# A change to a kernel

A Trainium2 kernel in raw Bass. Each change is traced through the code before it is run; then its result is given, and at the end why.

## The inputs

From the reference program:

~~~python
kernel_name = 'mk_xattn_ffn_d1_seqx_r2_27e98e'
~~~

The reference program's inputs, by name, type and shape:

~~~text
x: float32 [1, 4096, 512]
ctx_1024: float32 [1, 3202, 512]
L0_xattn_Wq: float32 [512, 512]
L0_xattn_bq: float32 [512]
L0_xattn_Wk: float32 [512, 512]
L0_xattn_bk: float32 [512]
L0_xattn_Wv: float32 [512, 512]
L0_xattn_bv: float32 [512]
L0_xattn_Wo: float32 [512, 512]
L0_xattn_bo: float32 [512]
L0_ffn_W_experts: float32 [8, 512, 512]
L0_ffn_b_experts: float32 [8, 512]
L0_ffn_W_router: float32 [8, 512]
L0_ffn_b_router: float32 [8]
~~~

## The kernel

This version passes the check below. Parts that the changes do not touch are left out, as marked.

~~~python
from contextlib import ExitStack
import concourse.bass as bass
from concourse import mybir
F32 = mybir.dt.float32
F32R = mybir.dt.float32r
U32 = mybir.dt.uint32
ROW = 516
RSTD_AT, SHIFT_AT, MIX_AT = 512, 513, 514
I32 = mybir.dt.int32
ALU = mybir.AluOpType
ACT = mybir.ActivationFunctionType
AX = mybir.AxisListType
ds = bass.ds
P = 128
CH = 512
EPS = 1e-5
HEADS, DH = 16, 32
HG = P // DH
WIDEST = 30.0
SLACK = 1.02
S_RING = 3
# ... lines 22 to 24 left out
REST_PAIR = 36
REST_AT = 22
REST_KEYS_AT = 9
# ... lines 28 to 34 stand in the diff
    S = ctxT.shape[1]
    KT = D // P
    NG = HEADS // HG
    NC = L // CH
    NSC = -(-S // CH)
    NT = -(-S // P)
    SP_ = NT * P
    LAST = S - (NT - 1) * P
    NE = br.shape[0]
    SCALE = float(DH) ** -0.5
    TPC = CH // P
    def dram(name, shape, dt):
        return nc.dram_tensor(name, shape, dt, kind="Internal").ap()
    kh_d = dram("kh_scratch", [P, NG, SP_], F32)
    kl_d = dram("kl_scratch", [P, NG, SP_], F32)
    v_d = dram("v_scratch", [P, NT, D], F32)
    qh_d = dram("qh_scratch", [P, NG, L], F32)
    ql_d = dram("ql_scratch", [P, NG, L], F32)
    shift_d = dram("shift_scratch", [HG, NG, L], F32)
    o_d = dram("o_scratch", [HEADS, P, KT, 2 * P], F32)
    table = dram("token_rows", [L, 2 * ROW], F32)
    ctx = ExitStack()
    with ctx:
        def sb(name, shape, dt, where=None):
            return (where or ctx).enter_context(nc.sbuf_tensor(name, shape, dt))
        def sem(name):
            return ctx.enter_context(nc.semaphore(name))
        psum = ctx.enter_context(nc.psum_tensor("psum", [P, 8, CH], F32))
        ident = sb("ident", [P, P], F32)
        ident_ready = sem("ident_ready")
        unbounded = sb("unbounded", [1, 1], I32)
        until_slots = ExitStack()
        q_st = [until_slots.enter_context(nc.sbuf_tensor("q_st0", [P, HG, CH], F32R, side="right"))]
        q_in = [sem(f"q_in{b}") for b in range(2)]
# ... lines 69 to 71 left out
        wr = sb("wr", [P, KT, NE], F32)
        bo_pair = sb("bo_pair", [P, D + P], F32R)
        br_all = sb("br_all", [P, NE], F32)
        small_in = sem("small_in")
        wo_in = sem("wo_in")
# ... lines 77 to 81 left out
        last = last_results(sb, sem, dram, shared_rows, o_d, o_stored)
        q_st.append(until_slots.enter_context(nc.sbuf_tensor("q_st1", [P, HG, CH], F32R, side="right")))
# ... lines 84 to 87 left out
        table_filled = sem("table_filled")
        attention(nc, ExitStack(), sb, sem, psum, unbounded, locals())
# ... lines 90 to 96 stand in the diff
            return sb0(name, shape, dt, mem)
        w_raw = [sb(f"w_raw_{n}", [P, KT, D], F32) for n in "kvq"]
# ... lines 99 to 116 left out
        squares = sb("squares", [P, NG, CH], F32R)
        of_head = sb("of_head", [P, NG, P], F32R)
        k_norms = sb("k_norms", [P, NSC], F32)
        q_norms = sb("q_norms", [P, NC], F32)
        k_norm = sb("k_norm", [P, 1], F32)
# ... lines 122 to 132 stand in the diff
        w_lo_ready = sem("w_lo_ready")
        wq_lo_ready = sem("wq_lo_ready")
# ... lines 135 to 156 left out
        x_lo = sem("x_lo")
        q_mm = sem("q_mm")
# ... lines 159 to 165 stand in the diff
        k_summed = sem("k_summed")
        q_summed = sem("q_summed")
        k_searched = sem("k_searched")
# ... lines 169 to 179 stand in the diff
        places = TPC // per_place
        pairs = (NSC - 1) // 2
        assert NSC % 2 == 1 and NC % 2 == 0 and HG * NG * NC == P
        K_SUM_BANK, Q_SUM_BANK = 0, 3
        LN_STEPS = TPC + 5
        half = NG // 2
# ... lines 186 to 192 left out
        def ahead(c, n):
            return not isinstance(c, int) or c + n < NC
        with nc.Block() as block:
            @block.sync
            def _(sp):
# ... lines 198 to 254 left out
                next_x(NC - 1, 1)
                for c in range(NC - 4, NC):
# ... lines 257 to 266 stand in the diff
                    sp.wait_ge(q_stored[b], 32 * (NC // 2))
            @block.gpsimd
# ... lines 269 to 295 left out
            def _(act):
# ... lines 297 to 345 left out
                def q_chunk(c, b, i):
# ... lines 347 to 349 left out
                    q_split(c, b, i, range(half, NG - 1))
                    if ahead(c, 2):
# ... lines 352 to 361 stand in the diff
                    dve.wait_ge(w_hi_ready, n + 1)
# ... lines 363 to 383 left out
                for k in range(KT):
                    last = k == KT - 1
                    for wanted, now, ready in ((2 * k + 1, w_hi_ready, w_lo_ready), (2 * k + 2, c_hi, c_lo)):
                        dve.wait_ge(now if last else first_hi, 1 if last else wanted)
# ... lines 388 to 394 stand in the diff
                        dve.memset(of_head[h * DH:(h + 1) * DH, j, HG * j + h:HG * j + h + 1].bitcast(F32), 1.0).then_inc(selector, 1)
# ... lines 396 to 410 left out
                    def step(ins, wait=True):
                        n[0] += 1
                        ins.then_inc(ln_step, 1)
                        if wait:
                            dve.wait_ge(ln_step, base + n[0])
# ... lines 416 to 464 left out
                dve.wait_ge(q_searched, NC)
                dve.tensor_reduce(k_norm[:], k_norms[:], AX.X, ALU.max).then_inc(fold, 1)
                dve.tensor_reduce(q_norm[:], q_norms[:], AX.X, ALU.max).then_inc(fold, 1)
# ... lines 468 to 482 stand in the diff
                    terms = [(k, a, b) for k in range(KT) for a, b in ((0, 0), (0, 1), (1, 0))]
                    for q, (k, a, b) in enumerate(terms):
                        mm = pe.matmul(psum[0:m, bank, 0:n], lhs[a](k), rhs[b](k), start=q == 0, stop=q == len(terms) - 1)
                    return mm
                def sum_squares(c, bank, w, squared, summed):
                    pe.wait_ge(squared, (c + 1) * NG)
                    for j in range(NG):
                        mm = pe.matmul(psum[:, bank, 0:w], of_head[:, j, :], squares[:, j, 0:w], start=j == 0, stop=j == NG - 1)
# ... lines 491 to 507 left out
                for k in range(KT):
# ... lines 509 to 515 left out
                    for j in range(NG):
                        terms = ((w_hi, a_hi), (w_hi, a_lo), (w_lo, a_hi))
                        for n, (W, A) in enumerate(terms):
                            mm = pe.matmul(psum[:, j, :], W[0][:, k, j * P:(j + 1) * P], A[0][:, k, :],
                                           start=k == 0 and n == 0, stop=last and n == len(terms) - 1)
                        if last:
# ... lines 522 to 528 stand in the diff
                    v_products(i * 2 + 1, 1, CH)
                    k_products(i * 2 + 2, 0, w_next)
                with pe.Fori(0, pairs - 1) as i:
# ... lines 532 to 558 left out
                def q_chunk(c, b, i):
# ... lines 560 to 564 left out
                    q_products(c, b, range(half, NG))
                q_chunks(pe, q_chunk)
                pe.wait_ge(q_searched, NC - 1)
# ... lines 568 to 575 stand in the diff
    spread_inv = sb("spread_inv", [P, CH // DH], F32)
# ... lines 577 to 583 left out
    o_left = sem("o_left")
# ... lines 585 to 596 stand in the diff
    part = q_st[i % 2][:, 2:4].rearrange("p h n -> p (h n)").rearrange("p (a k r) -> p a k r", a=2, r=P)
    return part[:, 0], part[:, 1]
def load_attended(eng, g, head):
    eng.dma_start(attended(g["q_st"], head).bitcast(F32), g["o_d"][head].rearrange("p k (u r) -> p k u r", u=2)).then_inc(g["o_in"][head % 2], 16)
# ... lines 601 to 608 left out
    dve.tensor_tensor(lo, attended(g["q_st"], i // 2)[:, :, i % 2, :].bitcast(F32), hi.bitcast(F32), ALU.subtract).then_inc(g["attended_low"], 1)
def project_rows(pe, psum, g, i, bank):
    hi, lo = attended_parts(g["q_st"], i)
    NG, wo_hi, wo_lo = g["NG"], g["wo_hi"], g["wo_lo"]
    pe.wait_ge(g["attended_low"], i + 1)
    terms = [(j, A, W) for j in range(NG) for A, W in ((hi, wo_hi), (hi, wo_lo), (lo, wo_hi))]
    bo, picks = g["bo_pair"][:, 0:g["D"]], g["bo_pair"][:, g["D"]:]
    pe.matmul(psum[:, bank, :], picks, bo, start=True, stop=False)
    for t, (j, A, W) in enumerate(terms):
        mm = pe.matmul(psum[:, bank, :], A[:, j, :], W[:, j, :], start=False, stop=t == len(terms) - 1)
    mm.then_inc(g["wo_mm"], 1)
def store_result(eng, a, j, c):
    place = a["o_d"].rearrange("n (a d) k r -> n d a k r", d=DH)
    b, k = c % 2, c // 2
    for h in range(HG):
        eng.dma_start(place[ds(j * HG + h, 1), :, 2 * b:2 * b + 2, ds(k, 1), :].rearrange("o d a x r -> (o d) a (x r)"),
                      a["o_sb"][c % 2][h * DH:(h + 1) * DH, :].rearrange("p (a r) -> p a r", a=2)).then_inc(a["o_stored"], 16)
# ... lines 626 to 644 left out
def attention(nc, mem, sb0, sem, psum, unbounded, g):
    S, SP_, NG, NC, NT, LAST, SCALE, D = (g[n] for n in "S SP_ NG NC NT LAST SCALE D".split())
    kh_d, kl_d, v_d, qh_d, ql_d, shift_d = (g[n] for n in "kh_d kl_d v_d qh_d ql_d shift_d".split())
    NIT = NG * NC
    NT = NT - 1
# ... lines 650 to 659 stand in the diff
    STORES = HG * 16
# ... lines 661 to 672 stand in the diff
        rest_mask = sb("rest_mask", [REST_ROWS, P], F32)
        rest_probs = sb("rest_probs", [REST_ROWS, CH], F32)
        rest_split = sb("rest_split", [REST_ROWS, CH], F32R)
# ... lines 676 to 678 left out
        wo_raw = even_sums[1]
# ... lines 680 to 682 left out
        neg = sb("neg", [P, HG, TPC], F32R)
        cuts = [0, *PIECE_ENDS, NT]
        pieces = [(a, b - a) for a, b in zip(cuts, cuts[1:])]
# ... lines 686 to 692 stand in the diff
        rest_used = sem("rest_used")
        ma_k_in = sem("ma_k_in")
        ma_q_in = sem("ma_q_in")
        ma_mm = sem("ma_mm")
        ma_max = sem("ma_max")
# ... lines 698 to 700 left out
        q_in = g["q_in"]
        k_in = [sem(f"k_in{b}") for b in range(2)]
        v_in = [sem(f"v_in{b}") for b in range(2)]
        odd_summed = sem("odd_summed")
        s_ready = sem("s_ready")
        exp_done = sem("exp_done")
        pv_done = sem("pv_done")
        added = sem("added")
        sums_ready, sums_copied, o_final, o_left = (results[n] for n in "sums_ready sums_copied o_final o_left".split())
        small_in, wo_in, wo_hi_ready, wo_lo_ready, o_stored = (
            g[n] for n in "small_in wo_in wo_hi_ready wo_lo_ready o_stored".split())
# ... lines 712 to 720 stand in the diff
            return n + (n >= REST_PAIR)
        def pair(n):
            return divmod(n - (n > REST_PAIR), 2)
        adds = NT - 2
# ... lines 725 to 729 left out
        def arrivals(j, n):
# ... lines 731 to 749 stand in the diff
                def divide(it):
                    spread_sums(pool, results, it)
                    broadcast_inverses(pool, results, it)
                for it in range(NIT - 1):
                    divide(it)
                    if it == 1:
                        pool.wait_ge(bo_high_ready, 1)
# ... lines 757 to 762 stand in the diff
                        load_k(sp, j, 0, S, ma_k_in)
                        with sp.Fori(0, NC) as c:
                            sp.wait_ge(ma_mm, j * (NC * TPC * HG * 2) + c * (TPC * HG * 2))
                            load_queries(sp, g, 0, j * NC + c, ma_q_in)
                            sp.wait_ge(ma_neg, j * NC + c + 1)
                            for h in range(HG):
# ... lines 769 to 833 stand in the diff
                sp.wait_ge(g["table_filled"], 32)
# ... lines 835 to 847 left out
                def step(it):
                    first = isinstance(it, int) and it == 0
                    for n in range(NP):
                        if n == FETCH_AT and not first:
                            fetch(it - 1)
                        if n == SUMS_COPY_AT and not first:
                            copy_sums(it - 1)
                        if n == FIRST_HIGH_AT and it == NIT - 1:
                            split_attended_high(act, g, 0)
                        t, half = pair(n)
                        slot = n % S_RING
                        if first and n == NP // 3:
                            act.wait_ge(wo_in, 16 * (3 * HG + 1))
                            act.activation(wo_hi, wo_raw[:], ACT.Copy).then_inc(wo_hi_ready, 1)
                            act.wait_ge(rest_v_stage, 3)
                            act.activation(rest_v[:], rest_raw[:], ACT.Copy).then_inc(rest_v_stage, 1)
                        if it == 1 and n == NP // 3:
                            act.wait_ge(small_in, 48)
                            act.activation(bo_pair[:, 0:D], bo_raw[:], ACT.Copy).then_inc(bo_high_ready, 1)
                        if n == REST_PAIR + 2:
                            act.wait_ge(exp_done, it * NP + (REST_PAIR + 1))
                            if not first:
                                act.wait_ge(rest_used, it)
                            act.activation(rest_split[:], rest_probs[:], ACT.Copy).then_inc(rest_high, 1)
                        act.wait_ge(s_ready, it * NP + (n + 1))
                        if n == REST_PAIR:
                            if not first:
                                act.wait_ge(rest_ready, it)
                            nc.scalar.activation(rest_probs[:], psum[0:REST_ROWS, 2 * slot, :], ACT.Exp, scale=SCALE).then_inc(exp_done, 1)
                            continue
                        if half == 0:
                            if it * NT + t >= P_RING:
                                was, u = divmod(it * NT + t - P_RING, NT)
                                act.wait_ge(pv_done, was * NT + u + 1)
                                act.wait_ge(added, was * adds + add_of(u) + 1)
                        nc.scalar.activation(probs[:, p_slot(it, t), 2 * half:2 * half + 2, :],
                                             psum[:, 2 * slot:2 * slot + 2, :], ACT.Exp, scale=SCALE).then_inc(exp_done, 1)
# ... lines 885 to 889 left out
            def _(dve):
                dve.memset(rest_raw[:], 0.0).then_inc(filled, 1)
# ... lines 892 to 898 stand in the diff
                                      ident[o:o + REST, o:o + REST:2].unsqueeze(2).to_broadcast([REST, HG, DH]),
                                      ident[o:o + REST, o + 1:o + REST:2].unsqueeze(2).to_broadcast([REST, HG, DH]), ALU.add).then_inc(rest_v_stage, 1)
                dve.wait_ge(rest_v_stage, 2)
                dve.tensor_copy(rest_ones[:], rest_mask[:]).then_inc(rest_v_stage, 1)
                with dve.If(dve.value_load(unbounded[0:1, 0:1], min_val=0, max_val=1) == 1):
                    with dve.Fori(0, NIT) as it:
                        k = 0
                        for t in range(TPC):
                            for h in range(HG):
                                for half in range(2):
# ... lines 909 to 911 left out
                                    dve.tensor_reduce(mx[:, t, h, half:half + 1],
                                                      psum[:, 4 * half:8, :].rearrange("p b n -> p (b n)")[:, 0:w], AX.X, ALU.max).then_inc(ma_max, 1)
                        dve.wait_ge(ma_max, (it + 1) * (TPC * HG * 2))
                        dve.tensor_tensor(mxx[:], mx[:, :, :, 0].rearrange("p t h -> p h t"), mx[:, :, :, 1].rearrange("p t h -> p h t"),
                                          ALU.max).then_inc(ma_fold, 1)
# ... lines 917 to 925 stand in the diff
                    dve.wait_ge(exp_done, it * NP + place(t, 1) + 1)
# ... lines 927 to 930 left out
                    if k > 1:
                        dve.wait_ge(added, it * adds + k - 1)
                    a = probs[:, p_slot(it, k)] if k < 2 else into[:]
                    nc.vector.tensor_tensor(into[:], a, probs[:, p_slot(it, t)], ALU.add).then_inc(added, 1)
                def step(it):
# ... lines 936 to 947 stand in the diff
                                              rest_split[DH:DH + REST, :].bitcast(F32), ALU.subtract).then_inc(rest_ready, 1)
                        if k == REST_LOW_AT and it == 0:
                            dve.wait_ge(rest_v_stage, 4)
                            dve.tensor_tensor(rest_v[2 * DH:], rest_raw[2 * DH:], rest_v[2 * DH:].bitcast(F32), ALU.subtract).then_inc(rest_v_stage, 1)
                        add(it, k)
                        if it > 0:
                            if k == INVERT_AT:
                                invert_sums(dve, results, it - 1)
                            if k == NORMALISE_AT:
                                normalise(dve, results, it - 1)
                        if k == FIRST_LOW_AT and it == NIT - 1:
                            split_attended_low(dve, g, 0)
# ... lines 960 to 962 left out
                    step(it)
# ... lines 964 to 1018 stand in the diff
                        pe.wait_ge(rest_v_stage, 5)
                    nc.tensor.matmul(psum[:, O_BANK, :], rest_v[:, it // NC, :], rest_split[:], start=False, stop=False)
                    pe.wait_ge(sums_copied, it)
                    nc.tensor.matmul(psum[:, SUM_BANK, :], rest_ones[:], rest_split[:], start=True, stop=False).then_inc(rest_used, 1)
                def over_keys(bank, lhs, rhs, start, stop):
                    for h in range(HG):
                        mm = nc.tensor.matmul(psum[h * DH:(h + 1) * DH, bank, :], lhs(h), rhs(h), start=start, stop=stop)
# ... lines 1026 to 1036 left out
                def sum_odd(it):
                    pe.wait_ge(added, it * adds + last_odd_add + 1)
                    over_keys(SUM_BANK, lambda h: ones[:], lambda h: odd_sums[:, h, :], False, False).then_inc(odd_summed, 1)
# ... lines 1040 to 1055 stand in the diff
                        if t == ODD_SUMS_AT and it > 0:
# ... lines 1057 to 1064 stand in the diff
                sum_odd(NIT - 1)
                sum_even(NIT - 1)
def routed_experts(nc, sb, sem, psum, ident, g):
    L, D, KT, NE = (g[n] for n in "L D KT NE".split())
    NTL = L // P
    K = 2
    NS = (L + NE * (P - 1)) // P
    table = g["table"]
# ... lines 1073 to 1075 left out
    before = sb("picked_before", [P, NTL + 1, K, NE], F32R)
# ... lines 1077 to 1090 left out
def route_tokens(nc, mem, sb0, sem, psum, ident, g, h):
    D, KT, NG, NE = (g[n] for n in "D KT NG NE".split())
    x, WeT, wr, br_all = (g[n] for n in "x WeT wr br_all".split())
    small_in, results, psum_sums = g["small_in"], g["last"], psum[:, 7, :]
    LAST = (HEADS // HG) * (g["L"] // CH) - 1
    STORES = HG * 16
    NTL, K, table, we_hi, we_lo, picked, before, mix = (h[n] for n in "NTL K table we_hi we_lo picked before mix".split())
# ... lines 1098 to 1102 left out
    ROUTE, SHARE, SCALE, CHOOSE, COUNT, EXPS, WEIGHTS = 6, 7, 5, 8, 10, 10, 11
    STEPS = (NGR - 1) * G4 + WEIGHTS + 1
    WO_BANKS, T_BANK, PART_BANK, R_BANK = 4, 4, 6, 7
# ... lines 1106 to 1109 left out
        def sb(name, shape, dt):
            return sb0(name, shape, dt, mem)
        we_raw = [sb(f"we_raw{b}", [P, D], F32) for b in range(RING)]
        xb = [sb(f"xb{b}", [P, D], F32) for b in range(RING)]
        rows = [sb(f"rows{b}", [P, G4, ROW], F32) for b in range(2)]
# ... lines 1115 to 1119 left out
        fold = sb("fold", [P, NE], F32)
# ... lines 1121 to 1261 left out
                def step(ins):
                    n[0] += 1
                    ins.then_inc(chain, 1)
                    dve.wait_ge(chain, n[0])
# ... lines 1266 to 1417 left out
def mix_experts(nc, mem, sb0, sem, psum, ident, g, h):
    D, KT, NE, L, out = (g[n] for n in "D KT NE L out".split())
    NTL, K, NS, table, we_hi, we_lo, picked, before, mix = (h[n] for n in "NTL K NS table we_hi we_lo picked before mix".split())
# ... lines 1421 to 1428 left out
    RANK_BANK, COUNT_BANK, PLACE_BANK, T_BANK = 0, 1, 2, 4
# ... lines 1430 to 1435 left out
        def sb(name, shape, dt):
            return sb0(name, shape, dt, mem)
# ... lines 1438 to 1460 left out
        place = xs[0].rearrange("p (i k e) -> p i k e", k=K, e=NE)
# ... lines 1462 to 1574 left out
                def step(ins):
                    c[0] += 1
                    ins.then_inc(chain, 1)
                    dve.wait_ge(chain, c[0])
# ... lines 1579 to 1746 left out
~~~

## The check

Each version is built for the chip and then run in the instruction-level simulator with its race detector on. The run must end, and the outputs must be finite and agree with the reference within bounds. A version can fail by a data race, a semaphore race, a deadlock, NaN or inf, wrong values, a read of memory that it has not written, or a refusal by the build. The simulator fills memory that was never written with NaN and refuses most reads of bytes that still belong to an earlier tile.

## Change 1, to the kernel above

~~~diff
--- before.py
+++ after.py
@@ -28,7 +28,9 @@
 REST_LOW_AT = 17
 SUMS_COPY_AT, INVERT_AT, NORMALISE_AT = 16, 9, 13
 FIRST_HIGH_AT, FIRST_LOW_AT = 40, 21
-LEAD = 7
+AHEAD_TILES = 2
+SHIFT_PART = 2
+TERMS = ((0, 0), (0, 1), (1, 0))
 PIECE_ENDS = (1, 4, 7, 10, 13, 16, 19, 22)
 def build_program(nc, x, ctxT, Wq, bq, Wk, bk, Wv, bv, Wo, bo, WeT, be, WrT, br, out):
     L, D = x.shape
@@ -90,7 +92,7 @@
         routed_experts(nc, sb, sem, psum, ident, locals())
 def projections(nc, mem, sb0, sem, psum, ident, ident_ready, unbounded, g):
     L, D, S, KT, NG, NC, NSC, NT, LAST, TPC = (g[n] for n in "L D S KT NG NC NSC NT LAST TPC".split())
-    x, ctxT, kh_d, kl_d, v_d, qh_d, ql_d, shift_d, SCALE = (g[n] for n in "x ctxT kh_d kl_d v_d qh_d ql_d shift_d SCALE".split())
+    x, ctxT, kh_d, kl_d, v_d, qh_d, ql_d, SCALE = (g[n] for n in "x ctxT kh_d kl_d v_d qh_d ql_d SCALE".split())
     last_w = S - (NSC - 1) * CH
     with mem:
         def sb(name, shape, dt):
@@ -122,11 +124,7 @@
         q_norm = sb("q_norm", [P, 1], F32)
         norms = sb("norms", [P, 1], F32)
         widest = sb("widest", [1, 1], F32)
-        bound = sb("bound", [1, 1], F32)
         too_wide = sb("too_wide", [1, 1], F32)
-        ones_row = sb("ones_row", [1, P], F32)
-        neg_bound = sb("neg_bound", [1, CH], F32)
-        neg_rows = squares[:, 0, :]
         w_in = {n: sem(f"w_in_{'kvq'[n]}") for n in (1, 2)}
         bias_in = sem("bias_in")
         w_hi_ready = sem("w_hi_ready")
@@ -159,7 +157,6 @@
         q_hi = sem("q_hi")
         q_lo = sem("q_lo")
         q_stored = [sem(f"q_stored{b}") for b in range(2)]
-        shift_stored = sem("shift_stored")
         selector = sem("selector")
         k_squared = sem("k_squared")
         q_squared = sem("q_squared")
@@ -169,11 +166,6 @@
         q_searched = sem("q_searched")
         fold = sem("fold")
         norms_turned = sem("norms_turned")
-        widest_ready = sem("widest_ready")
-        bound_ready = sem("bound_ready")
-        neg_ready = sem("neg_bound_ready")
-        neg_spread = sem("neg_bound_spread")
-        neg_rows_ready = sem("neg_rows_ready")
         ctx_v = ctxT.rearrange("(k p) s -> p k s", p=P)
         x_v = x.rearrange("(u p s) d -> p s u d", p=P, s=HEADS)
         per_place = L // HEADS // P
@@ -257,10 +249,6 @@
                     store_q(c, c % 2)
                 sp.wait_ge(q_stored[0], 32)
                 load_queries(sp, g, 0, 0, g["q_in"][0])
-                sp.wait_ge(neg_rows_ready, 1)
-                sp.dma_start(shift_d.rearrange("g j (c n) -> (g j c) n", n=CH), neg_rows.bitcast(F32)).then_inc(shift_stored, 16)
-                sp.wait_ge(shift_stored, 16)
-                load_shift(sp, g, 0, 0, g["q_in"][0])
                 for b in range(2):
                     sp.wait_ge(k_stored[b], 32 * ((NSC + 1 - b) // 2))
                     sp.wait_ge(v_stored[b], 16 * ((NSC + 1 - b) // 2 + (1 - b)))
@@ -352,10 +340,6 @@
                         x_stats(c + 2)
                     q_split(c, b, i, range(NG - 1, NG))
                 q_chunks(act, q_chunk)
-                act.wait_ge(widest_ready, 1)
-                act.activation(bound[:], widest[:], ACT.Sqrt, scale=SLACK).then_inc(bound_ready, 1)
-                act.wait_ge(neg_spread, 1)
-                act.activation(neg_rows, psum[:, Q_SUM_BANK, :], ACT.Copy).then_inc(neg_rows_ready, 1)
             @block.vector
             def _(dve):
                 def w_low(n):
@@ -388,7 +372,6 @@
                         raw_k, hi_k, lo_k = (w_raw[0], w_hi[0], w_lo[0]) if ready is w_lo_ready else (raw[0], a_hi[0], a_lo[0])
                         dve.tensor_tensor(lo_k[:, k, :], raw_k[:, k, :], hi_k[:, k, :].bitcast(F32), ALU.subtract).then_inc(ready if last else first_lo, 1)
                 dve.memset(of_head[:].bitcast(F32), 0.0).then_inc(selector, 1)
-                dve.memset(ones_row[:], 1.0).then_inc(selector, 1)
                 dve.wait_ge(selector, 1)
                 for j in range(NG):
                     for h in range(HG):
@@ -468,15 +451,14 @@
                 dve.wait_ge(fold, 2)
                 dve.tensor_tensor(norms[:], k_norm[:], q_norm[:], ALU.mult).then_inc(fold, 1)
                 dve.wait_ge(norms_turned, 1)
-                dve.tensor_reduce(widest[:], psum[0:1, K_SUM_BANK, 0:P], AX.X, ALU.max).then_inc(widest_ready, 1)
-                dve.wait_ge(bound_ready, 1)
-                dve.tensor_scalar(neg_bound[:], ones_row[:, 0:1].to_broadcast([1, CH]), bound[:], -1.0, ALU.mult, ALU.mult).then_inc(neg_ready, 1)
-                dve.tensor_scalar(too_wide[:], bound[:], WIDEST / SCALE, None, ALU.is_le).then_inc(fold, 1)
+                dve.tensor_reduce(widest[:], psum[0:1, K_SUM_BANK, 0:P], AX.X, ALU.max).then_inc(fold, 1)
                 dve.wait_ge(fold, 4)
+                dve.tensor_scalar(too_wide[:], widest[:], (WIDEST / SCALE) ** 2 / SLACK, None, ALU.is_le).then_inc(fold, 1)
+                dve.wait_ge(fold, 5)
                 dve.tensor_scalar(too_wide[:], too_wide[:], -1.0, 1.0, ALU.mult, ALU.add).then_inc(fold, 1)
-                dve.wait_ge(fold, 5)
+                dve.wait_ge(fold, 6)
                 dve.tensor_copy(unbounded[:], too_wide[:]).then_inc(fold, 1)
-                dve.wait_ge(fold, 6)
+                dve.wait_ge(fold, 7)
             @block.tensor
             def _(pe):
                 def products(bank, m, n, lhs, rhs):
@@ -522,7 +504,7 @@
                             mm.then_inc(k_mm, 1)
                 pe.wait_ge(w_hi_ready, 2)
                 pe.wait_ge(w_lo_ready, 2)
-                pe.wait_ge(selector, 2 + HEADS)
+                pe.wait_ge(selector, 1 + HEADS)
                 def ctx_pair(i, w_next):
                     v_products(i * 2, 0, CH)
                     k_products(i * 2 + 1, 1, CH)
@@ -568,8 +550,6 @@
                 sum_squares(NC - 1, Q_SUM_BANK, CH, q_squared, q_summed)
                 pe.wait_ge(fold, 3)
                 pe.transpose(psum[0:1, K_SUM_BANK, 0:P], norms[:], ident[:]).then_inc(norms_turned, 1)
-                pe.wait_ge(neg_ready, 1)
-                pe.matmul(psum[:, Q_SUM_BANK, :], ones_row[:], neg_bound[:], start=True, stop=True).then_inc(neg_spread, 1)
 def last_results(sb, sem, dram, shared_rows, o_d, o_stored):
     recip, o_sb = shared_rows[:, 0, :], [shared_rows[:, 1 + b, :] for b in range(2)]
     spread = sb("spread", [P, CH // DH], F32)
@@ -585,12 +565,11 @@
     o_final = sem("o_final")
     return locals()
 def load_queries(sp, g, b, it, count):
-    for r, src in enumerate((g["qh_d"], g["ql_d"], g["qh_d"])):
-        sp.dma_start(g["q_st"][b][r * DH:(r + 1) * DH, :, :].bitcast(F32),
-                     src.rearrange("(h d) j l -> d h (j l)", d=DH)[:, :, ds(it * CH, CH)]).then_inc(count, 16)
+    for part, src in enumerate((g["qh_d"], g["ql_d"])):
+        sp.dma_start(g["q_st"][b][:, part, :].bitcast(F32), src.rearrange("p j l -> p (j l)")[:, ds(it * CH, CH)]).then_inc(count, 16)
 def load_shift(sp, g, b, it, count):
-    sp.dma_start(g["q_st"][b][3 * DH:3 * DH + 1, :, :].bitcast(F32),
-                 g["shift_d"].rearrange("(o h) j l -> o h (j l)", o=1)[:, :, ds(it * CH, CH)]).then_inc(count, 16)
+    sp.dma_start(g["q_st"][b][0:P:DH, SHIFT_PART, :].bitcast(F32),
+                 g["shift_d"].rearrange("h j l -> h (j l)")[:, ds(it * CH, CH)]).then_inc(count, 16)
 def attended(q_st, head):
     return q_st[head % 2][:, 0:2].rearrange("p h n -> p (h n)").rearrange("p (k u r) -> p k u r", u=2, r=P)
 def attended_parts(q_st, i):
@@ -650,10 +629,8 @@
     REST = HG * LAST
     REST_ROWS = 2 * DH + REST
     NP = 2 * NT + 1
-    ROWS = 3 * DH
-    FILLS = 4
+    FILLS = 7 + HG
     ident = g["ident"]
-    SH = ROWS
     O_BANK, SUM_BANK = 6, 7
     results = g["last"]
     TPC = CH // P
@@ -661,12 +638,14 @@
     with mem:
         def sb(name, shape, dt):
             return sb0(name, shape, dt, mem)
-        k_st = sb("k_st", [SH + 1, HG, S], F32R)
-        q_st = [q[0:SH + 1] for q in g["q_st"]]
+        k_st = sb("k_st", [P, 2, S], F32R)
+        q_st = g["q_st"]
+        shift_ones = sb("shift_ones", [P, P], F32R)
         v_st = sb("v_st", [P, NT, P], F32)
         ones = sb("ones", [P, DH], F32)
         bo_raw = sb("bo_raw", [P, D], F32)
-        rest_k = sb("rest_k", [SH + 1, HG * (REST_ROWS + LAST)], F32R)
+        rest_k = sb("rest_k", [P, 2, 3 * DH], F32R)
+        rest_shift = sb("rest_shift", [P, 3 * DH], F32R)
         rest_v = sb("rest_v", [REST_ROWS, NG, P], F32R)
         rest_raw = sb("rest_raw", [REST_ROWS, NG, P], F32)
         rest_ones = sb("rest_ones", [REST_ROWS, P], F32R)
@@ -686,7 +665,7 @@
         K_PIECES = len(pieces)
         piece_of = {a: n for n, (a, _) in enumerate(pieces)}
         filled = sem("filled")
-        rows_filled = sem("rows_filled")
+        picks_filled = sem("picks_filled")
         rest_v_stage = sem("rest_v_stage")
         rest_high = sem("rest_high")
         rest_ready = sem("rest_ready")
@@ -712,9 +691,8 @@
         wo_hi, wo_lo, wr, bo_pair, br_all = (g[n] for n in "wo_hi wo_lo wr bo_pair br_all".split())
         bo_high_ready = g["bo_high_ready"]
         def load_k(sp, j, first, n, count):
-            for r, src in enumerate((kh_d, kh_d, kl_d)):
-                sp.dma_start(k_st[r * DH:(r + 1) * DH, :, first:first + n].bitcast(F32),
-                             src[:, ds(j, 1), first:first + n].rearrange("(h d) o s -> d (h o) s", d=DH)).then_inc(count, 16)
+            for part, src in enumerate((kh_d, kl_d)):
+                sp.dma_start(k_st[:, part:part + 1, first:first + n].bitcast(F32), src[:, ds(j, 1), first:first + n]).then_inc(count, 16)
         assert NP % S_RING == 0 and LAST == 2
         def place(t, half):
             n = 2 * t + half
@@ -731,19 +709,17 @@
             return j * -(-(K_PIECES - n % 2) // 2) + n // 2 + 1
         def piece_end(n):
             return S if n == K_PIECES - 1 else sum(pieces[n]) * P
-        def fill_rows(eng, heads, count):
-            for n, (a, m) in enumerate(pieces):
-                eng.memset(k_st[SH:SH + 1, heads[0]:heads[1], a * P:piece_end(n)].bitcast(F32), 1.0).then_inc(count, 1)
+        def queries_in(it, shifted):
+            per = 48 if shifted else 32
+            return per * (it // 2 + 1) - (16 if shifted and it % 2 == 0 else 0)
         with nc.Block() as block:
             @block.gpsimd
             def _(pool):
-                fill_rows(pool, (0, HG // 2), rows_filled)
-                pool.wait_ge(rows_filled, K_PIECES)
-                pool.memset(bo_pair[:, D:].bitcast(F32), 0.0).then_inc(rows_filled, 1)
-                pool.wait_ge(rows_filled, K_PIECES + 1)
+                pool.memset(bo_pair[:, D:].bitcast(F32), 0.0).then_inc(picks_filled, 1)
+                pool.wait_ge(picks_filled, 1)
                 for r in (0, DH):
-                    pool.memset(bo_pair[r:r + 1, D:].bitcast(F32), 1.0).then_inc(rows_filled, 1)
-                pool.wait_ge(rows_filled, K_PIECES + 3)
+                    pool.memset(bo_pair[r:r + 1, D:].bitcast(F32), 1.0).then_inc(picks_filled, 1)
+                pool.wait_ge(picks_filled, 3)
                 pool.wait_ge(wo_hi_ready, 1)
                 pool.tensor_tensor(wo_lo, wo_raw[:], wo_hi.bitcast(F32), ALU.subtract).then_inc(wo_lo_ready, 1)
                 pool.wait_ge(wo_lo_ready, 1)
@@ -757,6 +733,65 @@
                         pool.tensor_tensor(bo_pair[DH:2 * DH, 0:D], bo_raw[DH:2 * DH, :], bo_pair[DH:2 * DH, 0:D].bitcast(F32), ALU.subtract).then_inc(wo_lo_ready, 1)
             @block.sync
             def _(sp):
+                def queries(it, b, shifted):
+                    load_queries(sp, g, b, it, q_in[b])
+                    if shifted:
+                        load_shift(sp, g, b, it, q_in[b])
+                def keys(j, before, n):
+                    a, m = pieces[n]
+                    if before is not None:
+                        sp.wait_ge(s_ready, before * NP + place(a + m - 1, 1) + 1)
+                    sp.wait_ge(k_in[n % 2], 32 * (arrivals(j, n) - 1))
+                    load_k(sp, j, a * P, piece_end(n) - a * P, k_in[n % 2])
+                def values(j, before, n):
+                    a, m = pieces[n]
+                    if before is not None:
+                        sp.wait_ge(pv_done, before * NT + (a + m))
+                    sp.wait_ge(v_in[n % 2], 16 * (arrivals(j, n) - 1))
+                    sp.dma_start(v_st[:, a:a + m, :], v_d[:, a:a + m, ds(j * P, P)]).then_inc(v_in[n % 2], 16)
+                def result(it):
+                    j, c = divmod(it, NC)
+                    sp.wait_ge(o_final, it + 1)
+                    store_result(sp, results, j, c)
+                def step(it, shifted):
+                    j, c = divmod(it, NC)
+                    reload = c == NC - 1 and j + 1 < NG
+                    if reload:
+                        for n in range(K_PIECES - 1):
+                            keys(j + 1, it, n)
+                            values(j + 1, it, n)
+                    if it > 0:
+                        result(it - 1)
+                    if reload:
+                        keys(j + 1, it, K_PIECES - 1)
+                    if it + 2 < NIT:
+                        sp.wait_ge(s_ready, (it + 1) * NP)
+                        queries(it + 2, it % 2, shifted)
+                    if reload:
+                        values(j + 1, it, K_PIECES - 1)
+                def weighted(shifted):
+                    keys(0, None, 0)
+                    for n in range(K_PIECES):
+                        if n > 0:
+                            keys(0, None, n)
+                        values(0, None, n)
+                    sp.wait_ge(filled, FILLS)
+                    queries(1, 1, shifted)
+                    for o in (0, DH, 2 * DH):
+                        for h in range(HG):
+                            sp.dma_start(rest_raw[o + h * LAST:o + (h + 1) * LAST, :, h * DH:(h + 1) * DH],
+                                         v_d[0:LAST, NT, :].rearrange("p (j x) -> p j x", j=NG)[:, :, h * DH:(h + 1) * DH]).then_inc(wo_in, 16)
+                    sp.dma_start(wo_raw[:], g["Wo"].rearrange("(j p) n -> p j n", p=P)).then_inc(wo_in, 16)
+                    sp.dma_start(wr[:], g["WrT"].rearrange("(k p) e -> p k e", p=P)).then_inc(small_in, 16)
+                    sp.dma_start(bo_raw[:], g["bo"].rearrange("(o n) -> o n", o=1).to_broadcast(list(bo_raw.shape))).then_inc(small_in, 16)
+                    sp.dma_start(br_all[:], g["br"].rearrange("(o n) -> o n", o=1).to_broadcast(list(br_all.shape))).then_inc(small_in, 16)
+                    sp.dma_start(g["table"][:, ROW:ROW + D], g["x"]).then_inc(g["table_filled"], 16)
+                    sp.dma_start(g["table"][:, ROW + D:2 * ROW], g["x"][:, 0:ROW - D]).then_inc(g["table_filled"], 16)
+                    for it in range(NIT - 1):
+                        step(it, shifted)
+                    sp.wait_ge(s_ready, (NIT - 1) * NP)
+                    load_attended(sp, g, 0)
+                    step(NIT - 1, shifted)
                 with sp.If(sp.value_load(unbounded[0:1, 0:1], min_val=0, max_val=1) == 1):
                     with sp.Fori(0, NG) as j:
                         sp.wait_ge(ma_mm, j * (NC * TPC * HG * 2))
@@ -769,65 +804,12 @@
                                 sp.dma_start(shift_d[h, ds(j, 1), ds(c * CH, CH)].rearrange("o (t p) -> p (o t)", p=P),
                                              neg[:, h, :].bitcast(F32), allow_slow_non_contiguous=True).then_inc(ma_stored, 16)
                     sp.wait_ge(ma_stored, NIT * HG * 16)
+                    sp.wait_ge(filled, FILLS)
                     load_queries(sp, g, 0, 0, ma_q_in)
                     load_shift(sp, g, 0, 0, ma_q_in)
-                def queries(it, b):
-                    load_queries(sp, g, b, it, q_in[b])
-                    load_shift(sp, g, b, it, q_in[b])
-                def keys(j, before, n):
-                    a, m = pieces[n]
-                    if before is not None:
-                        sp.wait_ge(s_ready, before * NP + place(a + m - 1, 1) + 1)
-                    sp.wait_ge(k_in[n % 2], 48 * (arrivals(j, n) - 1))
-                    load_k(sp, j, a * P, piece_end(n) - a * P, k_in[n % 2])
-                def values(j, before, n):
-                    a, m = pieces[n]
-                    if before is not None:
-                        sp.wait_ge(pv_done, before * NT + (a + m))
-                    sp.wait_ge(v_in[n % 2], 16 * (arrivals(j, n) - 1))
-                    sp.dma_start(v_st[:, a:a + m, :], v_d[:, a:a + m, ds(j * P, P)]).then_inc(v_in[n % 2], 16)
-                def result(it):
-                    j, c = divmod(it, NC)
-                    sp.wait_ge(o_final, it + 1)
-                    store_result(sp, results, j, c)
-                def step(it):
-                    j, c = divmod(it, NC)
-                    reload = c == NC - 1 and j + 1 < NG
-                    if reload:
-                        for n in range(K_PIECES - 1):
-                            keys(j + 1, it, n)
-                            values(j + 1, it, n)
-                    if it > 0:
-                        result(it - 1)
-                    if reload:
-                        keys(j + 1, it, K_PIECES - 1)
-                    if it + 2 < NIT:
-                        sp.wait_ge(s_ready, (it + 1) * NP)
-                        queries(it + 2, it % 2)
-                    if reload:
-                        values(j + 1, it, K_PIECES - 1)
-                keys(0, None, 0)
-                for n in range(K_PIECES):
-                    if n > 0:
-                        keys(0, None, n)
-                    values(0, None, n)
-                queries(1, 1)
-                sp.wait_ge(filled, FILLS)
-                for o in (0, DH, 2 * DH):
-                    for h in range(HG):
-                        sp.dma_start(rest_raw[o + h * LAST:o + (h + 1) * LAST, :, h * DH:(h + 1) * DH],
-                                     v_d[0:LAST, NT, :].rearrange("p (j x) -> p j x", j=NG)[:, :, h * DH:(h + 1) * DH]).then_inc(wo_in, 16)
-                sp.dma_start(wo_raw[:], g["Wo"].rearrange("(j p) n -> p j n", p=P)).then_inc(wo_in, 16)
-                sp.dma_start(wr[:], g["WrT"].rearrange("(k p) e -> p k e", p=P)).then_inc(small_in, 16)
-                sp.dma_start(bo_raw[:], g["bo"].rearrange("(o n) -> o n", o=1).to_broadcast(list(bo_raw.shape))).then_inc(small_in, 16)
-                sp.dma_start(br_all[:], g["br"].rearrange("(o n) -> o n", o=1).to_broadcast(list(br_all.shape))).then_inc(small_in, 16)
-                sp.dma_start(g["table"][:, ROW:ROW + D], g["x"]).then_inc(g["table_filled"], 16)
-                sp.dma_start(g["table"][:, ROW + D:2 * ROW], g["x"][:, 0:ROW - D]).then_inc(g["table_filled"], 16)
-                for it in range(NIT - 1):
-                    step(it)
-                sp.wait_ge(s_ready, (NIT - 1) * NP)
-                load_attended(sp, g, 0)
-                step(NIT - 1)
+                    weighted(True)
+                with sp.Else():
+                    weighted(False)
                 sp.wait_ge(s_ready, NIT * NP)
                 load_attended(sp, g, 1)
                 sp.wait_ge(o_stored, (NIT - 1) * STORES)
@@ -892,7 +874,13 @@
                 dve.memset(rest_k[:].bitcast(F32), 0.0).then_inc(filled, 1)
                 dve.memset(rest_mask[:], 0.0).then_inc(filled, 1)
                 dve.memset(ones[:], 1.0).then_inc(filled, 1)
-                fill_rows(dve, (HG // 2, HG), filled)
+                dve.memset(shift_ones[:].bitcast(F32), 1.0).then_inc(filled, 1)
+                for b in range(2):
+                    dve.memset(q_st[b][:, SHIFT_PART, :].bitcast(F32), 0.0).then_inc(filled, 1)
+                dve.memset(rest_shift[:].bitcast(F32), 0.0)
+                dve.wait_ge(filled, 7)
+                for h in range(HG):
+                    dve.memset(rest_shift[h * DH:h * DH + 1, :].rearrange("p (o x) -> p o x", x=DH)[:, :, h * LAST:(h + 1) * LAST].bitcast(F32), 1.0).then_inc(filled, 1)
                 dve.wait_ge(filled, FILLS)
                 for o in (0, DH):
                     dve.tensor_tensor(rest_mask[o:o + REST, :].rearrange("p (h d) -> p h d", d=DH),
@@ -917,9 +905,8 @@
                         dve.wait_ge(ma_fold, it + 1)
                         dve.wait_ge(ma_stored, it * (HG * 16))
                         dve.tensor_scalar(neg[:], mxx[:], -1.0, None, ALU.mult).then_inc(ma_neg, 1)
-                def rest_places(o):
-                    n = REST_ROWS + LAST
-                    return rest_k.rearrange("p (h x) -> p h x", x=n)[:, :, o:o + LAST]
+                def rest_places(h):
+                    return rest_k[h * DH:(h + 1) * DH].rearrange("p a (o x) -> p a o x", x=DH)[:, :, :, h * LAST:(h + 1) * LAST]
                 def add(it, k):
                     t = k + 2
                     into = odd_sums if t % 2 else even_sums[it % 2]
@@ -936,12 +923,9 @@
                     for k in range(adds):
                         if k == REST_KEYS_AT and it % NC == 0:
                             dve.wait_ge(filled, FILLS)
-                            dve.wait_ge(k_in[(K_PIECES - 1) % 2], 48 * arrivals(it // NC, K_PIECES - 1))
-                            if it == 0:
-                                dve.wait_ge(rows_filled, K_PIECES)
-                                dve.wait_ge(filled, FILLS + K_PIECES)
-                            for o in (0, DH, 2 * DH):
-                                dve.tensor_copy(rest_places(o), k_st[:, :, S - LAST:S])
+                            dve.wait_ge(k_in[(K_PIECES - 1) % 2], 32 * arrivals(it // NC, K_PIECES - 1))
+                            for h in range(HG):
+                                dve.tensor_copy(rest_places(h), k_st[h * DH:(h + 1) * DH, :, S - LAST:S].unsqueeze(2).to_broadcast([DH, 2, 3, LAST]))
                         if k == REST_LOW_AT:
                             dve.wait_ge(rest_high, it + 1)
                             dve.tensor_tensor(rest_split[DH:DH + REST, :], rest_probs[DH:DH + REST, :],
@@ -964,55 +948,43 @@
                 split_attended_low(dve, g, 1)
             @block.tensor
             def _(pe):
-                with pe.If(pe.value_load(unbounded[0:1, 0:1], min_val=0, max_val=1) == 1):
-                    with pe.Fori(0, NG) as j:
-                        with pe.Fori(0, NC) as c:
-                            it = j * NC + c
-                            pe.wait_ge(ma_k_in, (j + 1) * 48)
-                            pe.wait_ge(ma_q_in, (it + 1) * 48)
-                            k = 0
-                            for t in range(TPC):
-                                for h in range(HG):
-                                    for half in range(2):
-                                        if k >= 2:
-                                            pe.wait_ge(ma_max, it * (TPC * HG * 2) + (k - 1))
-                                        elif k == 0:
-                                            pe.wait_ge(ma_max, it * (TPC * HG * 2))
-                                        k += 1
-                                        for b in range(4 * half, min(4 * half + 4, -(-S // CH))):
-                                            w = min(CH, S - b * CH)
-                                            mm = pe.matmul(psum[:, b, 0:w], q_st[0][0:ROWS, h, t * P:(t + 1) * P],
-                                                           k_st[0:ROWS, h, b * CH:b * CH + w], start=True, stop=True)
-                                        mm.then_inc(ma_mm, 1)
-                    pe.wait_ge(ma_q_in, (NIT * 3 + 4) * 16)
-                def scores(it, n):
-                    b, (t, half) = it % 2, pair(n)
-                    if n == 0:
-                        pe.wait_ge(q_in[b], (it // 2 + 1) * 64)
-                    if t in piece_of and half == 0 and n != REST_PAIR:
-                        pe.wait_ge(k_in[piece_of[t] % 2], 48 * arrivals(it // NC, piece_of[t]))
-                        if it == 0:
-                            pe.wait_ge(rows_filled, piece_of[t] + 1)
-                            pe.wait_ge(filled, FILLS + piece_of[t] + 1)
-                    slot = n % S_RING
-                    if it * NP + n >= S_RING:
-                        pe.wait_ge(exp_done, it * NP + n + 1 - S_RING)
-                    if n == REST_PAIR:
-                        if it % NC == 0:
-                            pe.wait_ge(added, it * adds + REST_KEYS_AT + 1)
+                def products(bank, h, b, t, term, start, stop):
+                    part, of = TERMS[term]
+                    rows = slice(h * DH, (h + 1) * DH)
+                    return nc.tensor.matmul(psum[:, bank, :], k_st[rows, part, t * P:(t + 1) * P], q_st[b][rows, of, :], start=start, stop=stop)
+                def scores(it, t, shifted):
+                    b, n = it % 2, place(t, 0)
+                    if t == 0:
+                        pe.wait_ge(q_in[b], queries_in(it, shifted))
+                    if t in piece_of:
+                        pe.wait_ge(k_in[piece_of[t] % 2], 32 * arrivals(it // NC, piece_of[t]))
+                    if it * NP + n + 1 >= S_RING:
+                        pe.wait_ge(exp_done, it * NP + n + 2 - S_RING)
+                    for term in range(len(TERMS)):
+                        last = term == len(TERMS) - 1 and not shifted
                         for h in range(HG):
-                            mm = nc.tensor.matmul(psum[0:REST_ROWS, 2 * slot, :], rest_k[:, h * REST_ROWS:(h + 1) * REST_ROWS],
-                                                  q_st[b][:, h, :], start=h == 0, stop=h == HG - 1)
-                        mm.then_inc(s_ready, 1)
-                        return
-                    for h in (2 * half, 2 * half + 1):
-                        mm = nc.tensor.matmul(psum[:, 2 * slot + h % 2, :], k_st[:, h, t * P:(t + 1) * P],
-                                              q_st[b][:, h, :], start=True, stop=True)
+                            bank = 2 * ((n + h // 2) % S_RING) + h % 2
+                            mm = products(bank, h, b, t, term, term == 0, last)
+                            if last and h % 2:
+                                mm.then_inc(s_ready, 1)
+                    if shifted:
+                        for h in range(HG):
+                            bank = 2 * ((n + h // 2) % S_RING) + h % 2
+                            row = slice(h * DH, h * DH + 1)
+                            mm = nc.tensor.matmul(psum[:, bank, :], shift_ones[row, :], q_st[b][row, SHIFT_PART, :], start=False, stop=True)
+                            if h % 2:
+                                mm.then_inc(s_ready, 1)
+                def rest_scores(it, shifted):
+                    b, bank = it % 2, 2 * (REST_PAIR % S_RING)
+                    pe.wait_ge(exp_done, it * NP + REST_PAIR + 1 - S_RING)
+                    if it % NC == 0:
+                        pe.wait_ge(added, it * adds + REST_KEYS_AT + 1)
+                    for term, (part, of) in enumerate(TERMS):
+                        mm = nc.tensor.matmul(psum[0:REST_ROWS, bank, :], rest_k[:, part, 0:REST_ROWS], q_st[b][:, of, :],
+                                              start=term == 0, stop=term == len(TERMS) - 1 and not shifted)
+                    if shifted:
+                        mm = nc.tensor.matmul(psum[0:REST_ROWS, bank, :], rest_shift[:, 0:REST_ROWS], q_st[b][:, SHIFT_PART, :], start=False, stop=True)
                     mm.then_inc(s_ready, 1)
-                def burst_end(t):
-                    e = 2 * t + LEAD
-                    e += e >= REST_PAIR
-                    return e + (S_RING - 1 - e) % S_RING
                 def weigh_rest(it):
                     pe.wait_ge(rest_ready, it + 1)
                     if it == 0:
@@ -1040,16 +1012,21 @@
                 def sum_even(it):
                     pe.wait_ge(added, (it + 1) * adds)
                     over_keys(SUM_BANK, lambda h: ones[:], lambda h: even_sums[it % 2][:, h, :], False, True).then_inc(sums_ready, 1)
-                pe.wait_ge(filled, FILLS)
-                def step(it):
-                    n = 0 if it == 0 else burst_end(NT - 1) + 1 - NP
+                def ahead(it, t, shifted):
+                    if t == NT:
+                        it, t = it + 1, 0
+                    elif t > NT:
+                        it, t = it + 1, t - NT
+                    if it < NIT:
+                        if 2 * t == REST_PAIR:
+                            rest_scores(it, shifted)
+                        scores(it, t, shifted)
+                def step(it, shifted):
                     for t in range(NT):
-                        while n <= burst_end(t):
-                            if n < NP:
-                                scores(it, n)
-                            elif it + 1 < NIT:
-                                scores(it + 1, n - NP)
-                            n += 1
+                        if it == 0 and t == 0:
+                            for u in range(AHEAD_TILES):
+                                ahead(0, u, shifted)
+                        ahead(it, t + AHEAD_TILES, shifted)
                         if t == REST_AT:
                             weigh_rest(it)
                         weigh(it, t)
@@ -1057,8 +1034,35 @@
                             sum_odd(it - 1)
                         if t == EVEN_SUMS_AT and it > 0:
                             sum_even(it - 1)
-                for it in range(NIT):
-                    step(it)
+                pe.wait_ge(filled, FILLS)
+                with pe.If(pe.value_load(unbounded[0:1, 0:1], min_val=0, max_val=1) == 1):
+                    with pe.Fori(0, NG) as j:
+                        with pe.Fori(0, NC) as c:
+                            it = j * NC + c
+                            pe.wait_ge(ma_k_in, (j + 1) * 32)
+                            pe.wait_ge(ma_q_in, (it + 1) * 32)
+                            k = 0
+                            for t in range(TPC):
+                                for h in range(HG):
+                                    rows = slice(h * DH, (h + 1) * DH)
+                                    for half in range(2):
+                                        if k >= 2:
+                                            pe.wait_ge(ma_max, it * (TPC * HG * 2) + (k - 1))
+                                        elif k == 0:
+                                            pe.wait_ge(ma_max, it * (TPC * HG * 2))
+                                        k += 1
+                                        for b in range(4 * half, min(4 * half + 4, -(-S // CH))):
+                                            w = min(CH, S - b * CH)
+                                            for term, (part, of) in enumerate(TERMS):
+                                                mm = pe.matmul(psum[:, b, 0:w], q_st[0][rows, of, t * P:(t + 1) * P],
+                                                               k_st[rows, part, b * CH:b * CH + w], start=term == 0, stop=term == len(TERMS) - 1)
+                                        mm.then_inc(ma_mm, 1)
+                    pe.wait_ge(ma_q_in, (NIT * 2 + 3) * 16)
+                    for it in range(NIT):
+                        step(it, True)
+                with pe.Else():
+                    for it in range(NIT):
+                        step(it, False)
                 pe.wait_ge(wo_lo_ready, 2)
                 pe.wait_ge(exp_done, NIT * NP)
                 project_rows(pe, psum, g, 0, 0)
~~~

### Trace

1. The diff, hunk by hunk.
- Constants: `LEAD` goes; `AHEAD_TILES`, `SHIFT_PART` and `TERMS` come.
- Projections: the bound, the negative rows, the `shift_d` store and five semaphores go. `fold` now runs to 7, and `selector` is waited at `1 + HEADS`.
- `load_queries` makes two 128-partition DMAs into parts 0 and 1 of `q_st`. `load_shift` writes part 2 on partitions 0, 32, 64, 96.
- Attention: `FILLS = 7 + HG`; `k_st` is `[P, 2, S]`; `shift_ones` and `rest_shift` are new; `rest_k` has a new shape; `rows_filled` becomes `picks_filled`.
- `load_k` makes two DMAs. Pool loses its row fills.
- SP: the main part is in `weighted(shifted)`, under If and Else.
- DVE: new memsets of `shift_ones`, `q_st` part 2 and `rest_shift`; the rest-key copy goes per head.
- PE: `scores` goes per tile with row tiles, plus `rest_scores` and `ahead`, under If and Else.

2. Sizes. `HG * NG * NC == P` with NG=4 gives NC=8, NIT=32. `NP % 3 == 0`, NSC odd, at most 8 banks and NT above 22 give NT=25 full tiles, S=3202, NP=51, K_PIECES=9. `k_st` falls from 51,232 to 25,616 bytes per partition; `shift_ones` adds 512 and `rest_shift` 384. Space shrinks.

3. Projection counts. `fold`: two reduces, then the product, make 3; PE waits 3 and transposes. The reduce of `widest` makes 4 (wait 4), the compare 5, the affine 6, the copy 7. Each reader waits for its writer. The old bound was sqrt(SLACK * widest), so the squared test `(WIDEST / SCALE) ** 2 / SLACK` is equivalent. `selector` is one clear plus 16 places = 17 = `1 + HEADS`. Closed.

4. Query counts. Projections load it=0 without shift: 32 on `q_in[0]`. Unshifted it=0 waits 32, it=2 waits 64, it=31 waits 512 on `q_in[1]`. Shifted: even it waits 48*(it//2+1)-16, that is 32 at it=0 and 80 at it=2; odd it=1 waits 48. In the searched branch, `ma_q_in` ends at (32*2+3)*16, matching 32 loads of two, then two, then the shift. Closed.

5. Key counts. Two DMAs per piece give 32. Even pieces are 0, 2, 4, 6, 8, so DVE waits `32 * arrivals(0, 8)` = 160 on `k_in[0]`, all five. At group 1 piece 0 the wait is 32*6. Each `keys` waits for the previous arrival on its semaphore. Closed.

6. PSUM ring. Tile 0 uses pairs 0, 1 in banks 0-3. Tile 1 has n=2: pair 2 in banks 4, 5 and pair 3 in banks 0, 1; the wait is `exp_done` 1, which frees pair 0. Tile 17 is 34, 35; `rest_scores` is 36 in bank 0 after `exp_done` 34 (pair 33); tile 18 is n=37 and waits 36, freeing pairs 34, 35. Tile 24 is 49, 50; the next iteration starts at 51 with slot 0. ACT reads the same banks. Increments at h=1 and h=3 come in pair order, and the Trainium skill's TensorE page says MATMULs finish in program order.

7. Do row tiles collide in a bank? In `scores` each h has its own bank for all three terms and for the one-row shift matmul, whose row starts on the same quadrant. Different row tiles therefore never write one bank together; reuse is behind `exp_done`. In the search, the bank reuse is behind `ma_max`. Accumulation starts at term 0 and stops at term 2 or at the shift. Closed.

8. Values. `q_st[:, part, it*CH:]` flattened over j, l gives offset j*L + c*CH. Partition h*32+d is the head's row for both K and Q. Terms are kh·qh, kh·ql, kl·qh, as before. `rest_k` columns o*32+h*2+l are nonzero only on head h's partitions, matching the rows of `rest_raw`. The copy is `[32, 2, 3, 2]` on both sides. Unshifted exponents are at most 30, finite in fp32.

9. Slot releases. `keys` waits `s_ready` at the tile's second pair, after all its terms. DVE rewrites `rest_k` at it=8 after the last piece's arrival, which followed `s_ready` 8*51, past rest pair 36 of it=7. `attended_parts` uses parts 2:4 of `q_st[0]` at it=31; it=30 is complete by then. Closed.

10. Shorter lead: can PE and ACT lock? Before `weigh(it, t)`, for t up to 15, PE has issued pairs to 2t+5. At t=0 that is pairs 0..5, so a fetch placed at n up to 6 is reachable. `FETCH_AT` stands in left-out lines; nothing printed shows a cycle. For `SUMS_COPY_AT` 16 the new order demands fewer exponentials than the old did. At it=0, the rest pair waits `added` 10, and DVE reaches it from tile 11, already scored.

11. DVE fills. With increment: `rest_raw`, `rest_k`, `rest_mask`, `ones`, `shift_ones`, `q_st` twice = 7. Next comes `dve.memset(rest_shift[:].bitcast(F32), 0.0)` with no `then_inc`, then `dve.wait_ge(filled, 7)`, then four memsets of 1.0 into `rest_shift[h * DH:h * DH + 1, ...]`, each incrementing: 11 = FILLS. The counts agree, so nothing hangs.

12. Does the wait at 7 cover the clear of `rest_shift`? The seventh increment belongs to the memset of `q_st[1]`, which stands before the clear. The value 7 can be reached with the clear still writing. The first ones-memset, partition 0, columns 0, 1, 32, 33, 64, 65, writes bytes that the clear writes. No semaphore orders these two writes.

13. Does the engine's own order suffice? The Trainium skill's VectorE page calls the queue strict FIFO but says the pipeline flush is not a data-visibility fence; its measured hazard is read-after-write, and for write-after-write it does not say. The kernel's comparable pair, the clear of `of_head`, increments `selector` and is waited on before the partial memsets; the `bo_pair` clear on Pool is treated likewise. The sync here fails to do that job. The unsignalled `rest_k` copies differ: PE waits on a later DVE increment, and nothing on DVE overlaps them before it.

14. Is the finding on the run path? The memsets come before `dve.If`, so they execute whichever branch is taken, near the start of attention.

15. Remaining: `q_st` part 2 is cleared by DVE while parts 0, 1 of `q_st[0]` hold loaded queries, disjoint bytes. SP waits `FILLS` before `load_shift` and `queries(1, 1)`. PE waits `FILLS` before both branches. `sp.Else` and `pe.Else` follow their If directly.

16. Weighing. Counts, banks, layouts and releases close. The open access found here is the overlapping pair of DVE writes to `rest_shift`, met early and on every schedule; a detector that asks for completion between overlapping accesses of one pipelined engine will report it. What could save the version is a detector that accepts in-order writes. The forecast is a data race on `rest_shift`.

Verdict before the run: it fails with a data race (chance of passing: 35 in 100).

### Result

The version failed with a data race.

~~~text
RaceCondition: Single-core race (core 0)
WRITE(rest_shift) without proper synchronization with prior op WRITE(rest_shift) which is DVE instruction #324, but this WRITE is only synchronized with DVE instructions through #323.
Prior Instruction I-8980 : DVE Memset out=[dt.float32@rest_shift_set:[[96, 128], [1, 96]]] mode=Const constant=0 
Current Instruction I-8982 : DVE Memset wait:S[filled]>=7 out=[dt.float32@rest_shift_set:[[96, 1], [32, 3], [1, 2]]] mode=Const constant=1065353216  update:S[filled]++1
~~~

## Trying a fix

Step 12 of the trace already found this fault: #324, I-8980, clears `rest_shift` without an increment, so I-8982's `filled` >= 7 covers DVE only through #323, the `q_st[1]` memset. The clear needs its own increment, the wait must count it, and `FILLS` must grow with it.

~~~diff
--- before.py
+++ after.py
@@ -630,5 +630,5 @@
     REST_ROWS = 2 * DH + REST
     NP = 2 * NT + 1
-    FILLS = 7 + HG
+    FILLS = 8 + HG
     ident = g["ident"]
     O_BANK, SUM_BANK = 6, 7
@@ -878,6 +878,6 @@
                 for b in range(2):
                     dve.memset(q_st[b][:, SHIFT_PART, :].bitcast(F32), 0.0).then_inc(filled, 1)
-                dve.memset(rest_shift[:].bitcast(F32), 0.0)
-                dve.wait_ge(filled, 7)
+                dve.memset(rest_shift[:].bitcast(F32), 0.0).then_inc(filled, 1)
+                dve.wait_ge(filled, 8)
                 for h in range(HG):
                     dve.memset(rest_shift[h * DH:h * DH + 1, :].rearrange("p (o x) -> p o x", x=DH)[:, :, h * LAST:(h + 1) * LAST].bitcast(F32), 1.0).then_inc(filled, 1)
~~~

Eight clears and fills now signal, the wait at 8 includes the zeroing of `rest_shift`, and four partial memsets bring `filled` to 12, which is `8 + HG`. All printed readers use `FILLS`, and no space is added. The remaining risk is a second fault behind this early stop, in the row-tiled scores, the branches or the shorter lead, where some lines are left out. The counts traced so far close, so passing is more likely than not. Chance of passing: 70 in 100.

The patched version passed the check.

The run confirms that counting the clear orders it before the partial memsets, and that no second fault stops this check; the patched version was not run on a chip. The patch cures the fault and keeps the whole change, at the price of one more increment before the wait. The forecast's "All printed readers use `FILLS`" is false: the patched `dve.wait_ge(filled, 8)` names the number itself. Its "The clear needs its own increment" is too strict: the message counts the DVE instructions through #323, so a clear placed before the last `q_st` memset would be covered by that memset's increment (not run).

## Why change 1 failed

The deciding rule comes from the message: two overlapping DVE writes need between them a wait that covers the first, or an explicit drain.

Before the change there was no `rest_shift`. The neighbouring clears of `rest_k` and `rest_mask` each carry an increment and are waited for through `FILLS` before anything writes over them.

For a chip the case is unclear (not run). The Trainium skill's VectorE page says the flush is no visibility fence, but its measurements are read-after-write. By its held model the h = 1 to 3 memsets start in another quadrant and are held; h = 0 starts in the clear's own quadrant and is not.

The trace in hindsight. The forecast was right, and steps 11 and 12 decided it. Step 1 is false in "five semaphores go": `shift_stored`, `widest_ready`, `bound_ready`, `neg_ready`, `neg_spread` and `neg_rows_ready` make six. Step 13 cites the wrong page: strict FIFO for VectorE stands on the TensorE and PSUM pages, while the VectorE page supplies the flush warning and the read-after-write measurements. Step 8 misnames the sliced tensor: `ds(it * CH, CH)` selects from the DRAM source `src`, while `q_st[b][:, part, :]` is only `CH` wide; the offset j*L + c*CH is right.

The result settles the doubt in step 16 whether the detector accepts in-order writes of DVE: it does not. Step 10 rested on the left-out value of `FETCH_AT`; the pass of the patched version shows no deadlock there in the checked run.

To carry over. When an initializing memset is added before partial memsets of the same buffer, check that the wait between them counts an increment of the clear itself or of a later compute instruction on the same engine, rather than only the increments issued earlier.
